# A change to a kernel

A Trainium2 kernel in Tile for eight cores. Each change is traced through the code before it is run; then its result is given, and at the end why.

## The inputs

From the reference program:

~~~python
kernel_name = 'mk_prb_d1_jaxref_r4_01b6f6'
~~~

The reference program's inputs, by name, type and shape, before any split over the cores:

~~~text
L0_attn_X: bfloat16 [8, 1024, 256]
L0_attn_W_Q: bfloat16 [8, 256, 32]
L0_attn_W_K: bfloat16 [8, 256, 32]
L0_attn_W_V: bfloat16 [8, 256, 32]
L0_attn_W_G: bfloat16 [256, 256]
L0_attn_W_O: bfloat16 [256, 256]
L0_attn_gn_weight: bfloat16 [256]
L0_attn_gn_bias: bfloat16 [256]
L0_ffn_w_gate: bfloat16 [704, 256]
L0_ffn_w_up: bfloat16 [704, 256]
L0_ffn_w_down: bfloat16 [256, 704]
~~~

## The kernel

This version passes the check below.

~~~python
import math
import ml_dtypes
import numpy as np
from concourse import bass, mybir
A = mybir.AluOpType
AF = mybir.ActivationFunctionType
dt = mybir.dt
AX = mybir.AxisListType
BF, F16, F32, I16 = dt.bfloat16, dt.float16, dt.float32, dt.int16
CORES = ("core_a", "core_b", "hbm")
def input_shard_spec():
    return {
        "L0_attn_X": (CORES, None, None),
        "L0_ffn_w_gate": (CORES, None),
        "L0_ffn_w_up": (CORES, None),
        "L0_ffn_w_down": (CORES, None),
    }
def _tables():
    d = 32
    gam = 1.0 - np.exp(np.linspace(math.log(1 / 32), math.log(1 / 128), 8))
    j = np.arange(16)
    zeta = (2.0 * j + 0.4 * d) / (1.4 * d)
    theta = 1.0 / 10000.0 ** (j / 16.0)
    i = np.arange(128)
    qc = np.zeros((256, 128))
    qs, kc, ks = qc.copy(), qc.copy(), qc.copy()
    tt = np.zeros((2, 128, 128))
    for h in range(8):
        for e in range(d):
            p, r = e // 2, h * 32 + e
            sg = -1.0 if e % 2 == 0 else 1.0
            up = gam[h] ** i * zeta[p] ** (i / 128.0)
            qc[r], qs[r] = up * np.cos(theta[p] * i), sg * up * np.sin(theta[p] * i)
            kc[r], ks[r] = np.cos(theta[p] * i) / up, sg * np.sin(theta[p] * i) / up
        for p in range(16):
            dec, ph = gam[h] ** 128 * zeta[p], 128.0 * theta[p]
            m, a = divmod(h * 32 + 2 * p, 128)
            tt[m, a, a] = dec * math.cos(ph)
            tt[m, a + 1, a] = dec * math.sin(ph)
            tt[m, a + 1, a + 1] = dec * math.cos(ph)
            tt[m, a, a + 1] = -dec * math.sin(ph)
    tab = np.stack([t.reshape(2, 128, 128).transpose(1, 0, 2) for t in (qc, qs, kc, ks)], 1)
    tab = np.ascontiguousarray(tab.reshape(128, 1024)).astype(np.float32)
    blk = np.kron(np.eye(4), np.ones((32, 32)))
    causal = (i[None, :] >= i[:, None]).astype(np.float32)
    cb = np.concatenate([np.eye(128), causal, blk, tt[0], tt[1]], 1)
    return tab, np.ascontiguousarray(cb).astype(ml_dtypes.bfloat16)
def kernel(tc, ins, outs):
    nc = tc.nc
    V, S, G, T = nc.vector, nc.scalar, nc.gpsimd, nc.tensor
    X = ins["L0_attn_X"]
    tab_d, cb_d = _tables()
    tab_d = nc.inline_tensor(tab_d, name="rot_tab")
    cb_d = nc.inline_tensor(cb_d, name="mat_tab")
    with (
        tc.tile_pool(name="c", bufs=1) as C,
        tc.tile_pool(name="w", bufs=2) as W,
        tc.tile_pool(name="mm", bufs=2, space=bass.MemoryType.PSUM) as PM,
        tc.tile_pool(name="gu", bufs=1, space=bass.MemoryType.PSUM) as PG,
        tc.tile_pool(name="tr", bufs=1, space=bass.MemoryType.PSUM) as PT,
        tc.tile_pool(name="po", bufs=1, space=bass.MemoryType.PSUM) as PO,
    ):
        wgu = C.tile([88, 2, 256], BF, name="wgu")
        wdn = C.tile([32, 704], BF, name="wdn")
        x = C.tile([128, 8, 256], BF, name="x")
        cb = C.tile([128, 5, 128], BF, name="cb")
        tab = C.tile([128, 4, 2, 128], F32, name="tab")
        wq, wk, wv, wg, wo = (C.tile([128, 2, 256], BF, name=n) for n in ("wq", "wk", "wv", "wg", "wo"))
        gn = C.tile([128, 4], BF, name="gn")
        nc.sync.dma_start(out=wgu[:, 0, :], in_=ins["L0_ffn_w_gate"][:, :])
        nc.scalar.dma_start(out=wgu[:, 1, :], in_=ins["L0_ffn_w_up"][:, :])
        nc.sync.dma_start(out=wdn[:], in_=ins["L0_ffn_w_down"][:, :])
        for t in range(4):
            nc.sync.dma_start(
                out=x[:, 2 * t : 2 * t + 2, :], in_=X[0, 256 * t : 256 * (t + 1), :].rearrange("(t p) e -> p t e", p=128)
            )
        nc.scalar.dma_start(out=cb[:], in_=cb_d[:, :].rearrange("p (a b) -> p a b", a=5))
        for w, n in ((wq, "Q"), (wk, "K"), (wv, "V")):
            src = ins["L0_attn_W_" + n][:, :, :].rearrange("h (b j) d -> j b h d", j=16)
            for k in range(2):
                for jj in range(8):
                    nc.scalar.dma_start(
                        out=w[16 * jj : 16 * jj + 16, k, :].rearrange("b (h d) -> b h d", h=8), in_=src[8 * k + jj]
                    )
        wgs = ins["L0_attn_W_G"][:, :].rearrange("(b j) n -> j b n", j=16)
        for k in range(2):
            nc.sync.dma_start(out=wg[:, k, :], in_=wgs[8 * k : 8 * k + 8])
        nc.sync.dma_start(out=wo[:], in_=ins["L0_attn_W_O"][:, :].rearrange("(k p) n -> p k n", p=128))
        nc.sync.dma_start(out=tab[:], in_=tab_d[:, :].rearrange("p (a m i) -> p a m i", a=4, m=2))
        with nc.allow_non_contiguous_dma("small"):
            nc.sync.dma_start(out=gn[:, 0:2], in_=ins["L0_attn_gn_weight"][:].rearrange("(k p) -> p k", p=128))
            nc.sync.dma_start(out=gn[:, 2:4], in_=ins["L0_attn_gn_bias"][:].rearrange("(k p) -> p k", p=128))
        ident, causal, blk = cb[:, 0, :], cb[:, 1, :], cb[:, 2, :]
        def quant(src, dst, P, g, nb, tag, deq):
            sc = W.tile([P, g, nb], F32, name="sc_" + tag)
            iv = W.tile([P, g, nb], BF, name="iv_" + tag)
            sb = W.tile([P, g, nb], BF, name="sb_" + tag)
            q = W.tile([P, g, 16, nb], F16, name="q_" + tag)
            V.tensor_reduce(
                out=sc[:], in_=src.rearrange("p g j b -> p g b j"), op=A.max, axis=AX.X, apply_absolute_value=True
            )
            V.tensor_scalar(
                out=sc[:], in0=sc[:], scalar1=2.0**14 / 6.0, scalar2=2.0**14 * 1e-12, op0=A.mult, op1=A.max
            )
            with nc.allow_low_precision("bf16 block scale"):
                V.reciprocal(out=iv[:], in_=sc[:])
            G.tensor_copy(out=sb[:], in_=sc[:])
            bc = lambda t: t[:].unsqueeze(2).broadcast_to([P, g, 16, nb])
            V.tensor_tensor(out=q[:], in0=src, in1=bc(iv), op=A.mult)
            qi = q[:].rearrange("p g j b -> p (g j b)").bitcast(I16)
            V.tensor_scalar(out=qi, in0=qi, scalar1=255.0, scalar2=None, op0=A.add)
            V.tensor_scalar(out=qi, in0=qi, scalar1=-512, scalar2=None, op0=A.bitwise_and)
            deq.tensor_tensor(out=dst, in0=q[:], in1=bc(sb), op=A.mult)
        wgq = C.tile([88, 2, 256], BF, name="wgq")
        wdq = C.tile([32, 704], BF, name="wdq")
        quant(
            wgu[:].rearrange("p g (b j) -> p g j b", j=16), wgq[:].rearrange("p g (j b) -> p g j b", j=16), 88, 2, 16, "w", V
        )
        quant(
            wdn[:].unsqueeze(1).rearrange("p g (b j) -> p g j b", j=16),
            wdq[:].unsqueeze(1).rearrange("p g (j b) -> p g j b", j=16),
            32, 1, 44, "d", V,
        )
        mine = C.tile([128, 544], BF, name="mine")
        V.memset(mine[64:128, 512:544], 0.0)
        pw = PT.tile([128, 1024], BF, name="trp")
        for g in range(2):
            for k in range(2):
                o = (2 * g + k) * 88
                T.transpose(out=pw[:, o : o + 88], in_=wgq[:, g, 128 * k : 128 * k + 128], identity=ident[:88, :88])
        for c in range(6):
            n = 128 if c < 5 else 64
            T.transpose(
                out=pw[:n, 352 + 32 * c : 384 + 32 * c], in_=wdq[:, 128 * c : 128 * c + n], identity=ident[:32, :32]
            )
        S.copy(out=mine[:, :512], in_=pw[:, :512])
        S.copy(out=mine[:64, 512:544], in_=pw[:64, 512:544])
        evg = C.tile([128, 4, 8, 88], BF, name="evg")
        evd = C.tile([128, 6, 8, 32], BF, name="evd")
        ev = [C.tile([128, 8, 256], BF, name=f"ev{t}") for t in range(8)]
        cc = tc.collective(
            replica_groups=[list(range(8))], shared_outs=[evg[:], evd[:]] + [e[:] for e in ev], sems=9
        )
        with cc as cc:
            inc = 0
            for g in range(4):
                inc += cc.remote_dma_broadcast_einops(
                    evg[:, g, :, :], mine[:, 88 * g : 88 * g + 88], remote_sem=cc.sems[8], repeat="R p f -> S p R f"
                )
            inc += cc.remote_dma_broadcast_einops(
                evd[:], mine[:, 352:544].rearrange("p (c n) -> p c n", c=6), remote_sem=cc.sems[8],
                repeat="R p c n -> S p c R n",
            )
            cc.wait_inc(cc.sems[8], inc, acquire=[evg[:], evd[:]])
            gT = evg[:].rearrange("p (g k) r f -> p g k (r f)", g=2)
            dT = evd[:].rearrange("p c r n -> p c (r n)")
            st = C.tile([128, 8, 6], F32, name="st")
            mv = C.tile([128, 8, 2], F32, name="mv")
            rs = C.tile([128, 8, 1], F32, name="rs")
            nm = C.tile([128, 8, 1], F32, name="nm")
            half = C.tile([128, 8], F32, name="half")
            V.memset(half[:], -0.5)
            xn = C.tile([128, 8, 256], BF, name="xn")
            xq = C.tile([128, 8, 256], BF, name="xq")
            xnT = C.tile([128, 2, 1024], BF, name="xnT")
            xqT = C.tile([128, 2, 1024], BF, name="xqT")
            jb = lambda ap: ap.rearrange("p t (j b) -> p t j b", j=16)
            for u in range(4):
                ts = slice(2 * u, 2 * u + 2)
                for t in range(2 * u, 2 * u + 2):
                    V.bn_stats(out=st[:, t, :], in_=x[:, t, :])
                    V.bn_aggr(out=mv[:, t, :], in_=st[:, t, :])
                V.tensor_scalar(out=rs[:, ts], in0=mv[:, ts, 1:2], scalar1=1e-5, scalar2=None, op0=A.add)
                G.tensor_tensor(out=rs[:, ts], in0=rs[:, ts], in1=half[:, ts].unsqueeze(2), op=A.pow)
                V.scalar_tensor_tensor(
                    out=nm[:, ts], in0=mv[:, ts, 0:1], scalar=-1.0, in1=rs[:, ts], op0=A.mult, op1=A.mult
                )
                for t in range(2 * u, 2 * u + 2):
                    S.activation(
                        out=xn[:, t, :].rearrange("p (j b) -> p j b", j=16),
                        in_=x[:, t, :].rearrange("p (b j) -> p j b", j=16),
                        func=AF.Identity, scale=rs[:, t], bias=nm[:, t],
                    )
                quant(jb(xn[:, ts, :]), jb(xq[:, ts, :]), 128, 2, 16, "x", G)
                for src, dstT in ((xn, xnT), (xq, xqT)):
                    p = PM.tile([128, 2, 2, 128], BF, name="mm")
                    for t in range(2):
                        for k in range(2):
                            T.transpose(out=p[:, k, t, :], in_=src[:, 2 * u + t, 128 * k : 128 * k + 128], identity=ident)
                    S.copy(
                        out=dstT[:, :, 256 * u : 256 * u + 256],
                        in_=p[:].rearrange("p k t f -> p k (t f)"),
                    )
            wqs = C.tile([128, 2, 256], BF, name="wqs")
            wks = C.tile([128, 2, 256], BF, name="wks")
            for w, ws in ((wq, wqs), (wk, wks)):
                a, b = (z[:].rearrange("p k (i two) -> p (k i) two", two=2) for z in (w, ws))
                G.tensor_copy(out=b[:, :, 0], in_=a[:, :, 1])
                G.tensor_copy(out=b[:, :, 1], in_=a[:, :, 0])
            wm = C.tile([128, 2, 8], F32, name="wm")
            wvc = C.tile([128, 2, 256], BF, name="wvc")
            wv4 = wv[:].rearrange("p k (h d) -> p k h d", h=8)
            V.tensor_reduce(out=wm[:], in_=wv4, op=A.add, axis=AX.X)
            G.tensor_scalar(out=wm[:], in0=wm[:], scalar1=1.0 / 32, scalar2=None, op0=A.mult)
            V.tensor_tensor(
                out=wvc[:].rearrange("p k (h d) -> p k h d", h=8), in0=wv4,
                in1=wm[:].unsqueeze(3).broadcast_to([128, 2, 8, 32]), op=A.subtract,
            )
            wow = C.tile([128, 2, 256], BF, name="wow")
            wob = C.tile([128, 2, 256], BF, name="wob")
            for k in range(2):
                G.tensor_scalar(out=wow[:, k, :], in0=wo[:, k, :], scalar1=gn[:, k : k + 1], scalar2=None, op0=A.mult)
                G.tensor_scalar(out=wob[:, k, :], in0=wo[:, k, :], scalar1=gn[:, 2 + k : 3 + k], scalar2=None, op0=A.mult)
            qT = C.tile([128, 2, 1024], BF, name="qT")
            kT = C.tile([128, 2, 1024], BF, name="kT")
            sgT = C.tile([128, 2, 1024], BF, name="sgT")
            vv = C.tile([128, 8, 256], BF, name="vv")
            for hf in range(2):
                tk = slice(512 * hf, 512 * hf + 512)
                for m in range(2):
                    ms = slice(128 * m, 128 * m + 128)
                    def proj(w):
                        p = PM.tile([128, 512], F32, name="mm")
                        for k in range(2):
                            T.matmul(out=p[:], lhsT=w[:, k, ms], rhs=xnT[:, k, tk], start=k == 0, stop=k == 1)
                        return p
                    for wa, wb, tb, dst in ((wq, wqs, 0, qT), (wk, wks, 2, kT)):
                        r1 = W.tile([128, 512], BF, name="r1")
                        r2 = W.tile([128, 512], BF, name="r2")
                        for w, r, ti in ((wa, r1, tb), (wb, r2, tb + 1)):
                            p = proj(w)
                            V.tensor_tensor(
                                out=r[:].rearrange("p (c i) -> p c i", c=4),
                                in0=p[:].rearrange("p (c i) -> p c i", c=4),
                                in1=tab[:, ti, m, :].unsqueeze(1).broadcast_to([128, 4, 128]), op=A.mult,
                            )
                        V.tensor_tensor(out=dst[:, m, tk], in0=r1[:], in1=r2[:], op=A.add)
                    p = proj(wg)
                    S.activation(out=sgT[:, m, tk], in_=p[:], func=AF.Silu)
                for u in range(2):
                    p = PM.tile([128, 2, 256], F32, name="mm")
                    for t in range(2):
                        tt = 4 * hf + 2 * u + t
                        for k in range(2):
                            T.matmul(
                                out=p[:, t, :], lhsT=xnT[:, k, 128 * tt : 128 * tt + 128], rhs=wvc[:, k, :],
                                start=k == 0, stop=k == 1,
                            )
                    S.copy(out=vv[:, 4 * hf + 2 * u : 4 * hf + 2 * u + 2, :], in_=p[:])
            zT = C.tile([128, 2, 1024], BF, name="zT")
            sbd = None
            for c in range(8):
                ck = slice(128 * c, 128 * c + 128)
                sT = W.tile([128, 4, 2, 128], BF, name="sT")
                p = PG.tile([128, 4, 512], F32, name="gu")
                for g in range(2):
                    for h in range(4):
                        hs = slice(32 * h, 32 * h + 32)
                        T.matmul(
                            out=p[:, h, 128 * g : 128 * g + 128], lhsT=kT[hs, g, ck], rhs=qT[hs, g, ck], start=True,
                            stop=True, tile_position=(32 * h, 0),
                        )
                V.tensor_tensor(
                    out=sT[:], in0=p[:, :, 0:256].rearrange("p h (g n) -> p h g n", g=2),
                    in1=causal.unsqueeze(1).unsqueeze(1).broadcast_to([128, 4, 2, 128]), op=A.mult,
                )
                y = PM.tile([128, 256], F32, name="mm")
                if c:
                    for m in range(2):
                        T.matmul(
                            out=y[:, 128 * m : 128 * m + 128], lhsT=qT[:, m, ck], rhs=sbd[:, m, :], start=m == 0,
                            stop=False, skip_group_check=True,
                        )
                for h in range(8):
                    T.matmul(
                        out=y[:, 32 * h : 32 * h + 32], lhsT=sT[:, h % 4, h // 4, :], rhs=vv[:, c, 32 * h : 32 * h + 32],
                        start=(not c) and h == 0, stop=h == 7, skip_group_check=True,
                    )
                ysb = W.tile([128, 256], BF, name="ysb")
                S.copy(out=ysb[:], in_=y[:])
                if c < 7:
                    p = PM.tile([128, 2, 128], F32, name="mm")
                    for m in range(2):
                        T.matmul(out=p[:, m, :], lhsT=kT[:, m, ck], rhs=cb[:, 3 + m, :], start=True, stop=True)
                    kk = W.tile([128, 2, 128], BF, name="kk")
                    S.copy(out=kk[:], in_=p[:])
                    p = PM.tile([128, 2, 128], F32, name="mm")
                    for m in range(2):
                        T.matmul(
                            out=p[:, m, :], lhsT=kk[:, m, :], rhs=vv[:, c, 128 * m : 128 * m + 128], start=True,
                            stop=c == 0,
                        )
                        if c:
                            T.matmul(out=p[:, m, :], lhsT=cb[:, 3 + m, :], rhs=sbd[:, m, :], start=False, stop=True)
                    sbd = W.tile([128, 2, 128], BF, name="sbd")
                    V.tensor_tensor(out=sbd[:], in0=p[:], in1=blk.unsqueeze(1).broadcast_to([128, 2, 128]), op=A.mult)
                ysq = W.tile([128, 256], F32, name="ysq")
                S.activation(out=ysq[:], in_=ysb[:], func=AF.Square)
                gs = W.tile([128, 8], F32, name="gs")
                V.tensor_reduce(out=gs[:], in_=ysq[:].rearrange("p (h d) -> p h d", h=8), op=A.add, axis=AX.X)
                G.tensor_scalar(out=gs[:], in0=gs[:], scalar1=1.0 / 32, scalar2=1e-5, op0=A.mult, op1=A.add)
                G.tensor_tensor(out=gs[:], in0=gs[:], in1=half[:], op=A.pow)
                yr = W.tile([128, 256], BF, name="yr")
                V.tensor_tensor(
                    out=yr[:].rearrange("p (h d) -> p h d", h=8), in0=ysb[:].rearrange("p (h d) -> p h d", h=8),
                    in1=gs[:].unsqueeze(2).broadcast_to([128, 8, 32]), op=A.mult,
                )
                p = PM.tile([128, 2, 128], BF, name="mm")
                for m in range(2):
                    T.transpose(out=p[:, m, :], in_=yr[:, 128 * m : 128 * m + 128], identity=ident)
                V.tensor_tensor(out=zT[:, :, ck], in0=p[:], in1=sgT[:, :, ck], op=A.mult)
            for c in range(8):
                ck = slice(128 * c, 128 * c + 128)
                gu = PG.tile([128, 4, 512], F32, name="gu")[:].rearrange("p a b -> p (a b)")
                for lo, hi in ((0, 512), (512, 704), (704, 1024), (1024, 1408)):
                    g, o = (0, 0) if lo < 704 else (1, 704)
                    for k in range(2):
                        T.matmul(
                            out=gu[:, lo:hi], lhsT=xqT[:, k, ck], rhs=gT[:, g, k, lo - o : hi - o], start=k == 0,
                            stop=k == 1, skip_group_check=True,
                        )
                sg = W.tile([128, 16, 44], BF, name="sg")
                hh = W.tile([128, 16, 44], BF, name="hh")
                S.activation(out=sg[:], in_=gu[:, 0:704].rearrange("p (b j) -> p j b", j=16), func=AF.Silu)
                V.tensor_tensor(
                    out=hh[:], in0=gu[:, 704:1408].rearrange("p (b j) -> p j b", j=16), in1=sg[:], op=A.mult
                )
                hq = W.tile([128, 16, 44], BF, name="hq")
                quant(hh[:].unsqueeze(1), hq[:].unsqueeze(1), 128, 1, 44, "h", G)
                hf = hq[:].rearrange("p j b -> p (j b)")
                p = PT.tile([128, 1024], BF, name="trp")
                for k in range(6):
                    n = 128 if k < 5 else 64
                    T.transpose(out=p[:n, 128 * k : 128 * k + 128], in_=hf[:, 128 * k : 128 * k + n], identity=ident)
                hT = W.tile([128, 6, 128], BF, name="hT")
                S.copy(out=hT[:, :5, :], in_=p[:, :640].rearrange("p (k f) -> p k f", k=5))
                S.copy(out=hT[:64, 5, :], in_=p[:64, 640:768])
                o = PO.tile([128, 256], F32, name="o")
                T.matmul(out=o[:], lhsT=ident, rhs=x[:, c, :], start=True, stop=False)
                for m in range(2):
                    T.matmul(out=o[:], lhsT=sgT[:, m, ck], rhs=wob[:, m, :], start=False, stop=False)
                    T.matmul(out=o[:], lhsT=zT[:, m, ck], rhs=wow[:, m, :], start=False, stop=False)
                for k in range(6):
                    n = 128 if k < 5 else 64
                    T.matmul(out=o[:], lhsT=hT[:n, k, :], rhs=dT[:n, k, :], start=False, stop=k == 5)
                ob = W.tile([128, 256], BF, name="ob")
                S.copy(out=ob[:], in_=o[:])
                i2 = cc.remote_dma_broadcast_einops(
                    ev[c][:], ob[:], remote_sem=cc.sems[c], repeat="R p f -> S p R f"
                )
                cc.wait_inc(cc.sems[c], i2, acquire=[ev[c][:]])
                nc.sync.dma_start(out=outs[0][:, ck, :].rearrange("r p e -> p r e"), in_=ev[c][:])
~~~

## The check

Each version is built for the chip and then run in the instruction-level simulator with its race detector on. The run must end, and the outputs must be finite and agree with the reference within bounds. A version can fail by a data race, a semaphore race, a deadlock, NaN or inf, wrong values, a read of memory that it has not written, or a refusal by the build. The simulator fills memory that was never written with NaN and refuses most reads of bytes that still belong to an earlier tile. Tile gives a tile its slot at its first write; tiles of one tag take their slots in the order in which the code first writes them, while other ready work may be reordered; a deadlock over slots is found when the kernel is built.

## Change 1, to the kernel above

~~~diff
--- before.py
+++ after.py
@@ -2,6 +2,7 @@
 import ml_dtypes
 import numpy as np
 from concourse import bass, mybir
+from concourse.libnrt import get_dma_mask_from_physical, logical_to_physical_core_id
 A = mybir.AluOpType
 AF = mybir.ActivationFunctionType
 dt = mybir.dt
@@ -39,11 +40,12 @@
             tt[m, a + 1, a] = dec * math.sin(ph)
             tt[m, a + 1, a + 1] = dec * math.cos(ph)
             tt[m, a, a + 1] = -dec * math.sin(ph)
-    tab = np.stack([t.reshape(2, 128, 128).transpose(1, 0, 2) for t in (qc, qs, kc, ks)], 1)
-    tab = np.ascontiguousarray(tab.reshape(128, 1024)).astype(np.float32)
+    tab = np.stack([t.reshape(2, 128, 128).transpose(1, 0, 2) for t in (qs, ks)], 1)
+    tab = np.ascontiguousarray(tab.reshape(128, 512)).astype(np.float32)
     blk = np.kron(np.eye(4), np.ones((32, 32)))
     causal = (i[None, :] >= i[:, None]).astype(np.float32)
-    cb = np.concatenate([np.eye(128), causal, blk, tt[0], tt[1]], 1)
+    cosb = [t.reshape(2, 128, 128)[m] for t in (qc, kc) for m in range(2)]
+    cb = np.concatenate([np.eye(128), causal, blk, tt[0], tt[1]] + cosb, 1)
     return tab, np.ascontiguousarray(cb).astype(ml_dtypes.bfloat16)
 def kernel(tc, ins, outs):
     nc = tc.nc
@@ -62,34 +64,30 @@
     ):
         wgu = C.tile([88, 2, 256], BF, name="wgu")
         wdn = C.tile([32, 704], BF, name="wdn")
-        x = C.tile([128, 8, 256], BF, name="x")
-        cb = C.tile([128, 5, 128], BF, name="cb")
-        tab = C.tile([128, 4, 2, 128], F32, name="tab")
-        wq, wk, wv, wg, wo = (C.tile([128, 2, 256], BF, name=n) for n in ("wq", "wk", "wv", "wg", "wo"))
+        x = [C.tile([128, 2, 256], BF, name=f"x{u}") for u in range(4)]
+        cb = C.tile([128, 9, 128], BF, name="cb")
+        tab = C.tile([128, 2, 2, 128], F32, name="tab")
+        wq, wk, wv = (C.tile([128, 8, 2, 32], BF, name=n) for n in ("wq", "wk", "wv"))
+        wg, wo = (C.tile([128, 2, 256], BF, name=n) for n in ("wg", "wo"))
         gn = C.tile([128, 4], BF, name="gn")
+        xs = [X[0, 256 * u : 256 * (u + 1), :].rearrange("(t p) e -> p t e", p=128) for u in range(4)]
         nc.sync.dma_start(out=wgu[:, 0, :], in_=ins["L0_ffn_w_gate"][:, :])
         nc.scalar.dma_start(out=wgu[:, 1, :], in_=ins["L0_ffn_w_up"][:, :])
-        nc.sync.dma_start(out=wdn[:], in_=ins["L0_ffn_w_down"][:, :])
-        for t in range(4):
-            nc.sync.dma_start(
-                out=x[:, 2 * t : 2 * t + 2, :], in_=X[0, 256 * t : 256 * (t + 1), :].rearrange("(t p) e -> p t e", p=128)
-            )
-        nc.scalar.dma_start(out=cb[:], in_=cb_d[:, :].rearrange("p (a b) -> p a b", a=5))
+        nc.sync.dma_start(out=x[0][:], in_=xs[0])
+        nc.scalar.dma_start(out=wdn[:], in_=ins["L0_ffn_w_down"][:, :])
+        nc.sync.dma_start(out=cb[:], in_=cb_d[:, :].rearrange("p (a b) -> p a b", a=9))
         for w, n in ((wq, "Q"), (wk, "K"), (wv, "V")):
-            src = ins["L0_attn_W_" + n][:, :, :].rearrange("h (b j) d -> j b h d", j=16)
-            for k in range(2):
-                for jj in range(8):
-                    nc.scalar.dma_start(
-                        out=w[16 * jj : 16 * jj + 16, k, :].rearrange("b (h d) -> b h d", h=8), in_=src[8 * k + jj]
-                    )
-        wgs = ins["L0_attn_W_G"][:, :].rearrange("(b j) n -> j b n", j=16)
-        for k in range(2):
-            nc.sync.dma_start(out=wg[:, k, :], in_=wgs[8 * k : 8 * k + 8])
-        nc.sync.dma_start(out=wo[:], in_=ins["L0_attn_W_O"][:, :].rearrange("(k p) n -> p k n", p=128))
-        nc.sync.dma_start(out=tab[:], in_=tab_d[:, :].rearrange("p (a m i) -> p a m i", a=4, m=2))
+            src = ins["L0_attn_W_" + n][:, :, :].rearrange("h (p k) d -> p h (k d)", k=2)
+            nc.scalar.dma_start(out=w[:].rearrange("p h k d -> p h (k d)"), in_=src)
+        nc.sync.dma_start(out=tab[:], in_=tab_d[:, :].rearrange("p (a m i) -> p a m i", a=2, m=2))
+        nc.sync.dma_start(out=x[1][:], in_=xs[1])
+        nc.sync.dma_start(out=wg[:], in_=ins["L0_attn_W_G"][:, :].rearrange("(p k) n -> p k n", k=2))
+        nc.sync.dma_start(out=x[2][:], in_=xs[2])
+        nc.sync.dma_start(out=x[3][:], in_=xs[3])
+        nc.gpsimd.dma_start(out=wo[:], in_=ins["L0_attn_W_O"][:, :].rearrange("(k p) n -> p k n", p=128))
         with nc.allow_non_contiguous_dma("small"):
-            nc.sync.dma_start(out=gn[:, 0:2], in_=ins["L0_attn_gn_weight"][:].rearrange("(k p) -> p k", p=128))
-            nc.sync.dma_start(out=gn[:, 2:4], in_=ins["L0_attn_gn_bias"][:].rearrange("(k p) -> p k", p=128))
+            nc.gpsimd.dma_start(out=gn[:, 0:2], in_=ins["L0_attn_gn_weight"][:].rearrange("(k p) -> p k", p=128))
+            nc.gpsimd.dma_start(out=gn[:, 2:4], in_=ins["L0_attn_gn_bias"][:].rearrange("(k p) -> p k", p=128))
         ident, causal, blk = cb[:, 0, :], cb[:, 1, :], cb[:, 2, :]
         def quant(src, dst, P, g, nb, tag, deq):
             sc = W.tile([P, g, nb], F32, name="sc_" + tag)
@@ -137,7 +135,7 @@
         S.copy(out=mine[:64, 512:544], in_=pw[:64, 512:544])
         evg = C.tile([128, 4, 8, 88], BF, name="evg")
         evd = C.tile([128, 6, 8, 32], BF, name="evd")
-        ev = [C.tile([128, 8, 256], BF, name=f"ev{t}") for t in range(8)]
+        ev = [C.tile([128, 7, 256], BF, name=f"ev{t}") for t in range(8)]
         cc = tc.collective(
             replica_groups=[list(range(8))], shared_outs=[evg[:], evd[:]] + [e[:] for e in ev], sems=9
         )
@@ -154,52 +152,15 @@
             cc.wait_inc(cc.sems[8], inc, acquire=[evg[:], evd[:]])
             gT = evg[:].rearrange("p (g k) r f -> p g k (r f)", g=2)
             dT = evd[:].rearrange("p c r n -> p c (r n)")
-            st = C.tile([128, 8, 6], F32, name="st")
-            mv = C.tile([128, 8, 2], F32, name="mv")
-            rs = C.tile([128, 8, 1], F32, name="rs")
-            nm = C.tile([128, 8, 1], F32, name="nm")
-            half = C.tile([128, 8], F32, name="half")
-            V.memset(half[:], -0.5)
-            xn = C.tile([128, 8, 256], BF, name="xn")
-            xq = C.tile([128, 8, 256], BF, name="xq")
-            xnT = C.tile([128, 2, 1024], BF, name="xnT")
-            xqT = C.tile([128, 2, 1024], BF, name="xqT")
-            jb = lambda ap: ap.rearrange("p t (j b) -> p t j b", j=16)
-            for u in range(4):
-                ts = slice(2 * u, 2 * u + 2)
-                for t in range(2 * u, 2 * u + 2):
-                    V.bn_stats(out=st[:, t, :], in_=x[:, t, :])
-                    V.bn_aggr(out=mv[:, t, :], in_=st[:, t, :])
-                V.tensor_scalar(out=rs[:, ts], in0=mv[:, ts, 1:2], scalar1=1e-5, scalar2=None, op0=A.add)
-                G.tensor_tensor(out=rs[:, ts], in0=rs[:, ts], in1=half[:, ts].unsqueeze(2), op=A.pow)
-                V.scalar_tensor_tensor(
-                    out=nm[:, ts], in0=mv[:, ts, 0:1], scalar=-1.0, in1=rs[:, ts], op0=A.mult, op1=A.mult
-                )
-                for t in range(2 * u, 2 * u + 2):
-                    S.activation(
-                        out=xn[:, t, :].rearrange("p (j b) -> p j b", j=16),
-                        in_=x[:, t, :].rearrange("p (b j) -> p j b", j=16),
-                        func=AF.Identity, scale=rs[:, t], bias=nm[:, t],
-                    )
-                quant(jb(xn[:, ts, :]), jb(xq[:, ts, :]), 128, 2, 16, "x", G)
-                for src, dstT in ((xn, xnT), (xq, xqT)):
-                    p = PM.tile([128, 2, 2, 128], BF, name="mm")
-                    for t in range(2):
-                        for k in range(2):
-                            T.transpose(out=p[:, k, t, :], in_=src[:, 2 * u + t, 128 * k : 128 * k + 128], identity=ident)
-                    S.copy(
-                        out=dstT[:, :, 256 * u : 256 * u + 256],
-                        in_=p[:].rearrange("p k t f -> p k (t f)"),
-                    )
-            wqs = C.tile([128, 2, 256], BF, name="wqs")
-            wks = C.tile([128, 2, 256], BF, name="wks")
+            wqs = C.tile([128, 8, 2, 32], BF, name="wqs")
+            wks = C.tile([128, 8, 2, 32], BF, name="wks")
             for w, ws in ((wq, wqs), (wk, wks)):
-                a, b = (z[:].rearrange("p k (i two) -> p (k i) two", two=2) for z in (w, ws))
+                a, b = (z[:].rearrange("p h k (i two) -> p (h k i) two", two=2) for z in (w, ws))
                 G.tensor_copy(out=b[:, :, 0], in_=a[:, :, 1])
                 G.tensor_copy(out=b[:, :, 1], in_=a[:, :, 0])
             wm = C.tile([128, 2, 8], F32, name="wm")
             wvc = C.tile([128, 2, 256], BF, name="wvc")
-            wv4 = wv[:].rearrange("p k (h d) -> p k h d", h=8)
+            wv4 = wv[:].rearrange("p h k d -> p k h d")
             V.tensor_reduce(out=wm[:], in_=wv4, op=A.add, axis=AX.X)
             G.tensor_scalar(out=wm[:], in0=wm[:], scalar1=1.0 / 32, scalar2=None, op0=A.mult)
             V.tensor_tensor(
@@ -211,106 +172,156 @@
             for k in range(2):
                 G.tensor_scalar(out=wow[:, k, :], in0=wo[:, k, :], scalar1=gn[:, k : k + 1], scalar2=None, op0=A.mult)
                 G.tensor_scalar(out=wob[:, k, :], in0=wo[:, k, :], scalar1=gn[:, 2 + k : 3 + k], scalar2=None, op0=A.mult)
-            qT = C.tile([128, 2, 1024], BF, name="qT")
-            kT = C.tile([128, 2, 1024], BF, name="kT")
-            sgT = C.tile([128, 2, 1024], BF, name="sgT")
-            vv = C.tile([128, 8, 256], BF, name="vv")
-            for hf in range(2):
-                tk = slice(512 * hf, 512 * hf + 512)
-                for m in range(2):
-                    ms = slice(128 * m, 128 * m + 128)
-                    def proj(w):
-                        p = PM.tile([128, 512], F32, name="mm")
+            half = C.tile([128, 16], F32, name="half")
+            G.memset(half[:], -0.5)
+            wgv = wg[:].rearrange("p k (h d) -> p h k d", h=8)
+            wsl = lambda w, k, m: w[:, 4 * m : 4 * m + 4, k, :]
+            jb = lambda ap: ap.rearrange("p t (j b) -> p t j b", j=16)
+            state = {"sbd": None}
+            grp = {}
+            def tokens(u):
+                st = W.tile([128, 2, 6], F32, name="st")
+                mv = W.tile([128, 2, 2], F32, name="mv")
+                rs = W.tile([128, 2, 1], F32, name="rs")
+                nm = W.tile([128, 2, 1], F32, name="nm")
+                xn = W.tile([128, 2, 256], BF, name="xn")
+                xq = W.tile([128, 2, 256], BF, name="xq")
+                xnT = W.tile([128, 2, 256], BF, name="xnT")
+                xqT = W.tile([128, 2, 256], BF, name="xqT")
+                for t in range(2):
+                    V.bn_stats(out=st[:, t, :], in_=x[u][:, t, :])
+                    V.bn_aggr(out=mv[:, t, :], in_=st[:, t, :])
+                V.tensor_scalar(out=rs[:], in0=mv[:, :, 1:2], scalar1=1e-5, scalar2=None, op0=A.add)
+                G.tensor_tensor(out=rs[:], in0=rs[:], in1=half[:, 0:2].unsqueeze(2), op=A.pow)
+                V.scalar_tensor_tensor(out=nm[:], in0=mv[:, :, 0:1], scalar=-1.0, in1=rs[:], op0=A.mult, op1=A.mult)
+                for t in range(2):
+                    S.activation(
+                        out=xn[:, t, :], in_=x[u][:, t, :], func=AF.Identity, scale=rs[:, t], bias=nm[:, t]
+                    )
+                quant(xn[:].rearrange("p t (b j) -> p t j b", j=16), jb(xq[:]), 128, 2, 16, "x", G)
+                xe = [[xn[:, t, k::2] for k in range(2)] for t in range(2)]
+                xj = [[xq[:, t, 128 * k : 128 * k + 128] for k in range(2)] for t in range(2)]
+                for src, dstT in ((xe, xnT), (xj, xqT)):
+                    p = PM.tile([128, 2, 2, 128], BF, name="mm")
+                    for t in range(2):
                         for k in range(2):
-                            T.matmul(out=p[:], lhsT=w[:, k, ms], rhs=xnT[:, k, tk], start=k == 0, stop=k == 1)
-                        return p
-                    for wa, wb, tb, dst in ((wq, wqs, 0, qT), (wk, wks, 2, kT)):
-                        r1 = W.tile([128, 512], BF, name="r1")
-                        r2 = W.tile([128, 512], BF, name="r2")
-                        for w, r, ti in ((wa, r1, tb), (wb, r2, tb + 1)):
-                            p = proj(w)
-                            V.tensor_tensor(
-                                out=r[:].rearrange("p (c i) -> p c i", c=4),
-                                in0=p[:].rearrange("p (c i) -> p c i", c=4),
-                                in1=tab[:, ti, m, :].unsqueeze(1).broadcast_to([128, 4, 128]), op=A.mult,
-                            )
-                        V.tensor_tensor(out=dst[:, m, tk], in0=r1[:], in1=r2[:], op=A.add)
-                    p = proj(wg)
-                    S.activation(out=sgT[:, m, tk], in_=p[:], func=AF.Silu)
-                for u in range(2):
+                            T.transpose(out=p[:, k, t, :], in_=src[t][k], identity=ident)
+                    S.copy(out=dstT[:], in_=p[:].rearrange("p k t f -> p k (t f)"))
+                qT = W.tile([128, 2, 256], BF, name="qT")
+                kT = W.tile([128, 2, 256], BF, name="kT")
+                sgT = W.tile([128, 2, 256], BF, name="sgT")
+                vv = W.tile([128, 2, 256], BF, name="vv")
+                def proj(w):
                     p = PM.tile([128, 2, 256], F32, name="mm")
-                    for t in range(2):
-                        tt = 4 * hf + 2 * u + t
+                    for m in range(2):
                         for k in range(2):
                             T.matmul(
-                                out=p[:, t, :], lhsT=xnT[:, k, 128 * tt : 128 * tt + 128], rhs=wvc[:, k, :],
-                                start=k == 0, stop=k == 1,
+                                out=p[:, m, :], lhsT=wsl(w, k, m), rhs=xnT[:, k, :], start=k == 0,
+                                stop=k == 1,
                             )
-                    S.copy(out=vv[:, 4 * hf + 2 * u : 4 * hf + 2 * u + 2, :], in_=p[:])
-            zT = C.tile([128, 2, 1024], BF, name="zT")
-            sbd = None
-            for c in range(8):
-                ck = slice(128 * c, 128 * c + 128)
-                sT = W.tile([128, 4, 2, 128], BF, name="sT")
-                p = PG.tile([128, 4, 512], F32, name="gu")
-                for g in range(2):
-                    for h in range(4):
-                        hs = slice(32 * h, 32 * h + 32)
+                    return p
+                ch = lambda t: t[:].rearrange("p m (c i) -> p m c i", c=2)
+                for wa, wb, ti, dst in ((wq, wqs, 0, qT), (wk, wks, 1, kT)):
+                    r0 = W.tile([128, 2, 256], BF, name="r0")
+                    r1 = W.tile([128, 2, 256], BF, name="r1")
+                    r2 = W.tile([128, 2, 256], BF, name="r2")
+                    S.copy(out=r0[:], in_=proj(wa)[:])
+                    p = proj(wb)
+                    V.tensor_tensor(
+                        out=ch(r2), in0=ch(p), in1=tab[:, ti].unsqueeze(2).broadcast_to([128, 2, 2, 128]), op=A.mult
+                    )
+                    V.tensor_tensor(
+                        out=ch(r1), in0=ch(r0),
+                        in1=cb[:, 5 + 2 * ti : 7 + 2 * ti, :].unsqueeze(2).broadcast_to([128, 2, 2, 128]), op=A.mult,
+                    )
+                    V.tensor_tensor(out=dst[:], in0=r1[:], in1=r2[:], op=A.add)
+                S.activation(out=sgT[:], in_=proj(wgv)[:], func=AF.Silu)
+                p = PM.tile([128, 2, 256], F32, name="mm")
+                for t in range(2):
+                    for k in range(2):
                         T.matmul(
-                            out=p[:, h, 128 * g : 128 * g + 128], lhsT=kT[hs, g, ck], rhs=qT[hs, g, ck], start=True,
-                            stop=True, tile_position=(32 * h, 0),
-                        )
+                            out=p[:, t, :], lhsT=xnT[:, k, 128 * t : 128 * t + 128], rhs=wvc[:, k, :], start=k == 0,
+                            stop=k == 1,
+                        )
+                S.copy(out=vv[:], in_=p[:])
+                grp[u] = qT, kT, sgT, vv, xqT
+            def retention(u):
+                qT, kT, sgT, vv, _ = grp[u]
+                ysb = W.tile([128, 2, 256], BF, name="ysb")
+                for i in range(2):
+                    c = 2 * u + i
+                    ck = slice(128 * i, 128 * i + 128)
+                    sbd = state["sbd"]
+                    sR = W.tile([128, 4, 2, 128], BF, name="sR")
+                    sT = W.tile([128, 4, 2, 128], BF, name="sT")
+                    p = PG.tile([128, 4, 512], F32, name="gu")
+                    for g in range(2):
+                        for h in range(4):
+                            hs = slice(32 * h, 32 * h + 32)
+                            T.matmul(
+                                out=p[:, h, 128 * g : 128 * g + 128], lhsT=kT[hs, g, ck], rhs=qT[hs, g, ck],
+                                start=True, stop=True, tile_position=(32 * h, 0),
+                            )
+                    S.copy(out=sR[:], in_=p[:, :, 0:256].rearrange("p h (g n) -> p h g n", g=2))
+                    G.affine_select(
+                        out=sT[:], in_=sR[:], pattern=[[0, 8], [1, 128]], compare_op=A.is_ge, fill=0.0, base=0,
+                        channel_multiplier=-1,
+                    )
+                    y = PM.tile([128, 256], F32, name="mm")
+                    if c:
+                        for m in range(2):
+                            T.matmul(
+                                out=y[:, 128 * m : 128 * m + 128], lhsT=qT[:, m, ck], rhs=sbd[:, m, :], start=m == 0,
+                                stop=False, skip_group_check=True,
+                            )
+                    for h in range(8):
+                        T.matmul(
+                            out=y[:, 32 * h : 32 * h + 32], lhsT=sT[:, h % 4, h // 4, :],
+                            rhs=vv[:, i, 32 * h : 32 * h + 32], start=(not c) and h == 0, stop=h == 7,
+                            skip_group_check=True,
+                        )
+                    S.copy(out=ysb[:, i, :], in_=y[:])
+                    if c < 7:
+                        p = PM.tile([128, 2, 128], F32, name="mm")
+                        for m in range(2):
+                            T.matmul(out=p[:, m, :], lhsT=kT[:, m, ck], rhs=cb[:, 3 + m, :], start=True, stop=True)
+                        kk = W.tile([128, 2, 128], BF, name="kk")
+                        S.copy(out=kk[:], in_=p[:])
+                        p = PM.tile([128, 2, 128], F32, name="mm")
+                        for m in range(2):
+                            T.matmul(
+                                out=p[:, m, :], lhsT=kk[:, m, :], rhs=vv[:, i, 128 * m : 128 * m + 128], start=True,
+                                stop=c == 0,
+                            )
+                            if c:
+                                T.matmul(out=p[:, m, :], lhsT=cb[:, 3 + m, :], rhs=sbd[:, m, :], start=False, stop=True)
+                        sbd = W.tile([128, 2, 128], BF, name="sbd")
+                        V.tensor_tensor(
+                            out=sbd[:], in0=p[:], in1=blk.unsqueeze(1).broadcast_to([128, 2, 128]), op=A.mult
+                        )
+                        state["sbd"] = sbd
+                ysq = W.tile([128, 2, 256], F32, name="ysq")
+                S.activation(out=ysq[:], in_=ysb[:], func=AF.Square)
+                gs = W.tile([128, 2, 8], F32, name="gs")
+                h8 = lambda t: t[:].rearrange("p t (h d) -> p t h d", h=8)
+                V.tensor_reduce(out=gs[:], in_=h8(ysq), op=A.add, axis=AX.X)
+                G.tensor_scalar(out=gs[:], in0=gs[:], scalar1=1.0 / 32, scalar2=1e-5, op0=A.mult, op1=A.add)
+                G.tensor_tensor(out=gs[:], in0=gs[:], in1=half[:].rearrange("p (t h) -> p t h", t=2), op=A.pow)
+                yr = W.tile([128, 2, 256], BF, name="yr")
                 V.tensor_tensor(
-                    out=sT[:], in0=p[:, :, 0:256].rearrange("p h (g n) -> p h g n", g=2),
-                    in1=causal.unsqueeze(1).unsqueeze(1).broadcast_to([128, 4, 2, 128]), op=A.mult,
+                    out=h8(yr), in0=h8(ysb), in1=gs[:].unsqueeze(3).broadcast_to([128, 2, 8, 32]), op=A.mult
                 )
-                y = PM.tile([128, 256], F32, name="mm")
-                if c:
+                p = PM.tile([128, 2, 2, 128], BF, name="mm")
+                for i in range(2):
                     for m in range(2):
-                        T.matmul(
-                            out=y[:, 128 * m : 128 * m + 128], lhsT=qT[:, m, ck], rhs=sbd[:, m, :], start=m == 0,
-                            stop=False, skip_group_check=True,
-                        )
-                for h in range(8):
-                    T.matmul(
-                        out=y[:, 32 * h : 32 * h + 32], lhsT=sT[:, h % 4, h // 4, :], rhs=vv[:, c, 32 * h : 32 * h + 32],
-                        start=(not c) and h == 0, stop=h == 7, skip_group_check=True,
-                    )
-                ysb = W.tile([128, 256], BF, name="ysb")
-                S.copy(out=ysb[:], in_=y[:])
-                if c < 7:
-                    p = PM.tile([128, 2, 128], F32, name="mm")
-                    for m in range(2):
-                        T.matmul(out=p[:, m, :], lhsT=kT[:, m, ck], rhs=cb[:, 3 + m, :], start=True, stop=True)
-                    kk = W.tile([128, 2, 128], BF, name="kk")
-                    S.copy(out=kk[:], in_=p[:])
-                    p = PM.tile([128, 2, 128], F32, name="mm")
-                    for m in range(2):
-                        T.matmul(
-                            out=p[:, m, :], lhsT=kk[:, m, :], rhs=vv[:, c, 128 * m : 128 * m + 128], start=True,
-                            stop=c == 0,
-                        )
-                        if c:
-                            T.matmul(out=p[:, m, :], lhsT=cb[:, 3 + m, :], rhs=sbd[:, m, :], start=False, stop=True)
-                    sbd = W.tile([128, 2, 128], BF, name="sbd")
-                    V.tensor_tensor(out=sbd[:], in0=p[:], in1=blk.unsqueeze(1).broadcast_to([128, 2, 128]), op=A.mult)
-                ysq = W.tile([128, 256], F32, name="ysq")
-                S.activation(out=ysq[:], in_=ysb[:], func=AF.Square)
-                gs = W.tile([128, 8], F32, name="gs")
-                V.tensor_reduce(out=gs[:], in_=ysq[:].rearrange("p (h d) -> p h d", h=8), op=A.add, axis=AX.X)
-                G.tensor_scalar(out=gs[:], in0=gs[:], scalar1=1.0 / 32, scalar2=1e-5, op0=A.mult, op1=A.add)
-                G.tensor_tensor(out=gs[:], in0=gs[:], in1=half[:], op=A.pow)
-                yr = W.tile([128, 256], BF, name="yr")
-                V.tensor_tensor(
-                    out=yr[:].rearrange("p (h d) -> p h d", h=8), in0=ysb[:].rearrange("p (h d) -> p h d", h=8),
-                    in1=gs[:].unsqueeze(2).broadcast_to([128, 8, 32]), op=A.mult,
-                )
-                p = PM.tile([128, 2, 128], BF, name="mm")
-                for m in range(2):
-                    T.transpose(out=p[:, m, :], in_=yr[:, 128 * m : 128 * m + 128], identity=ident)
-                V.tensor_tensor(out=zT[:, :, ck], in0=p[:], in1=sgT[:, :, ck], op=A.mult)
-            for c in range(8):
-                ck = slice(128 * c, 128 * c + 128)
+                        T.transpose(out=p[:, m, i, :], in_=yr[:, i, 128 * m : 128 * m + 128], identity=ident)
+                zT = W.tile([128, 2, 256], BF, name="zT")
+                V.tensor_tensor(out=zT[:], in0=p[:].rearrange("p m i f -> p m (i f)"), in1=sgT[:], op=A.mult)
+                grp[u] += (zT,)
+            def ffn(c):
+                u, i = divmod(c, 2)
+                _, _, sgT, _, xqT, zT = grp[u]
+                ck = slice(128 * i, 128 * i + 128)
                 gu = PG.tile([128, 4, 512], F32, name="gu")[:].rearrange("p a b -> p (a b)")
                 for lo, hi in ((0, 512), (512, 704), (704, 1024), (1024, 1408)):
                     g, o = (0, 0) if lo < 704 else (1, 704)
@@ -336,7 +347,7 @@
                 S.copy(out=hT[:, :5, :], in_=p[:, :640].rearrange("p (k f) -> p k f", k=5))
                 S.copy(out=hT[:64, 5, :], in_=p[:64, 640:768])
                 o = PO.tile([128, 256], F32, name="o")
-                T.matmul(out=o[:], lhsT=ident, rhs=x[:, c, :], start=True, stop=False)
+                T.matmul(out=o[:], lhsT=ident, rhs=x[u][:, i, :], start=True, stop=False)
                 for m in range(2):
                     T.matmul(out=o[:], lhsT=sgT[:, m, ck], rhs=wob[:, m, :], start=False, stop=False)
                     T.matmul(out=o[:], lhsT=zT[:, m, ck], rhs=wow[:, m, :], start=False, stop=False)
@@ -345,8 +356,27 @@
                     T.matmul(out=o[:], lhsT=hT[:n, k, :], rhs=dT[:n, k, :], start=False, stop=k == 5)
                 ob = W.tile([128, 256], BF, name="ob")
                 S.copy(out=ob[:], in_=o[:])
-                i2 = cc.remote_dma_broadcast_einops(
-                    ev[c][:], ob[:], remote_sem=cc.sems[c], repeat="R p f -> S p R f"
-                )
-                cc.wait_inc(cc.sems[c], i2, acquire=[ev[c][:]])
-                nc.sync.dma_start(out=outs[0][:, ck, :].rearrange("r p e -> p r e"), in_=ev[c][:])
+                gather(c, ob)
+            def gather(c, ob):
+                rows = outs[0][:, 128 * c : 128 * c + 128, :].rearrange("r p e -> p r e")
+                for arm in tc.SwitchCoreId([mybir.EngineType.Pool, mybir.EngineType.SP], n=256):
+                    rank = arm.logical % 8
+                    chip = [logical_to_physical_core_id(arm.logical - rank + r, arm.node_id_4) for r in range(8)]
+                    if rank:
+                        cc.remote_dma(
+                            ev[c][:, rank - 1, :], ob[:], remote_sem=cc.sems[c], pid=chip[0] % 8,
+                            routing_id=arm.pa.rid, dma_engine_mask=get_dma_mask_from_physical(chip[rank], chip[0]),
+                        )
+                    else:
+                        n = sum(get_dma_mask_from_physical(chip[r], chip[0]).bit_count() for r in range(1, 8))
+                        cc.wait_inc(cc.sems[c], n, acquire=[ev[c][:]])
+                        nc.sync.dma_start(out=rows[:, 0:1, :], in_=ob[:].unsqueeze(1))
+                        nc.sync.dma_start(out=rows[:, 1:8, :], in_=ev[c][:])
+            tokens(0)
+            tokens(1)
+            for u in range(4):
+                retention(u)
+                if u + 2 < 4:
+                    tokens(u + 2)
+                ffn(2 * u)
+                ffn(2 * u + 1)
~~~

### Trace

1. Hunks in order.
- Import of two core-id helpers.
- `tab` keeps sines only (512 columns). The cosines move to bf16 blocks 5 to 8 of `cb`.
- `x` becomes four tiles; `wq`, `wk`, `wv` become `[128, 8, 2, 32]` with one DMA each. `wg` rows become `(p k)`. `wo` and `gn` load from the Pool queue.
- `ev` shrinks from 8 rows to 7.
- Normalisation, projections, retention and FFN become `tokens`, `retention` and `ffn`. Their `C` tiles become `W` tiles (2 slots per tag).
- Causal multiply becomes a ScalarE copy into `sR` plus `G.affine_select`.
- The output broadcast becomes `gather`: ranks 1 to 7 send to rank 0, and rank 0 stores.

2. Does the contraction order still match? `"h (p k) d -> p h (k d)"` puts weight row 2p+k at partition p, half k. `wg` uses `"(p k) n -> p k n"`, the same rows. The activation side is `xn[:, t, k::2]`; after transposition, partition p holds feature 2p+k. They agree. `wsl(w, k, m)` takes heads 4m to 4m+3, giving 4·32 = 128 columns in order h·32+d, the row order of `_tables`. `wv4` views `p h k d` as `p k h d`, so `wvc[:, k, :]` follows the same rows.

3. Does the quantised branch still match the FFN weights? `xn` is now in natural order, and `quant` receives it as `"p t (b j) -> p t j b"`. Its destination `jb(xq[:])` is in j-b order. `wgq` was written in j-b order and is transposed in halves 128k, as `xj` is. Nothing is permuted.

4. The rotary tables. `cosb` order is qc m0, qc m1, kc m0, kc m1. `cb[:, 5 + 2 * ti : 7 + 2 * ti, :]` gives blocks 5,6 for ti=0 and 7,8 for ti=1. `tab[:, ti]` is `[128, 2, 128]`: qs, then ks. The broadcasts form `[128, 2, 2, 128]` against `ch(...)`, whose dims are m, c, i. `r0` and the cosines are now bf16. That adds two roundings of about 0.4 percent at most to a term that was already stored as bf16 in `r1`. The largest decay factor is about 0.969^-127 · 3.5, near 200, well inside bf16 range. This is a small numeric cost.

5. Is the mask right? With `base=0`, `channel_multiplier=-1` and pattern `[[0, 8], [1, 128]]`, the value is n - p, kept where n >= p. The `causal` of the removed multiply is `i[None, :] >= i[:, None]`, the same set. `sR` and `sT` are SBUF tiles, so Pool touches no PSUM; the Trainium skill's PSUM page forbids that access. The PSUM read is the ScalarE copy, which is legal.

6. PSUM. Banks: `mm` 2, `gu` 4, `trp` 1, `o` 1, total 8. `proj` fills `[128, 2, 256]` fp32 = 2048 bytes, one bank. For m=1, `start` clears the bank's bits, but the m=0 pair has already finished, so its data stays. In retention, head h goes to bank h of `gu` at row tile 32h, so different row tiles never share a bank. For `y` with c>=1, only m=0 starts; the m=1 columns find clear bits and overwrite, then the heads add. At c=0, h=0 starts and the others overwrite clear columns.

7. Slots over the new order: tokens 0, tokens 1, retention 0, tokens 2, ffn 0, ffn 1, retention 1, tokens 3, and so on. Tags `xqT` and `sgT` hold groups 0 and 1. The third `xqT`, from `tokens(2)`, needs group 0's slot, which `ffn(0)` and `ffn(1)` still read, and both are written later in the code. Is that a cycle? `ffn` needs `gu`, `trp`, `o`, and W tags `sg`, `hh`, `hq`, `*_h`, `hT`, `ob`. None is first written by `tokens(2)`.
While waiting, `tokens(2)` can hold one `mm` slot (the `xj` transposes waiting on `xqT`) and the other (`proj(wgv)` waiting on `sgT`). `ffn` uses no `mm`. So `ffn(0)` and `ffn(1)` are ready work that can go ahead; they release the slots, and `tokens(2)` resumes before retention 1 needs `mm`.

8. Other tags. `qT`, `kT` and `vv` of group 2 need only retention 0, which is earlier. `zT` of group 2 needs ffn 0 and 1, earlier than retention 2. `sbd` at c=2 reuses c=0's slot, whose readers are both at c=1. In the last trip, c=7 reads the `sbd` of c=6 and allocates none.

9. Are all new buffers written before being read? `half` is memset on Pool across 16 columns; `half[:, 0:2]` and the `(t h)` view stay inside. `ysb[:, i, :]` is written for i=0,1 before `Square`. `wqs` gets both parities from `"p (h k i) two"`. `grp[u]` has five entries at `retention` and six at `ffn`, unpacked in matching order. `hT` rows 64 to 127 of block 5 stay unread.

10. `gather`. Rank r from 1 to 7 writes `ev[c][:, rank - 1, :]`, slots 0 to 6, disjoint. Each tile is used for one c only, so no reuse can race. Rank 0 waits on `cc.sems[c]` for the sum of mask bit counts over exactly those seven senders, using the same function and argument order as the sends. One increment per chosen engine would make that an exact total, so no subset can satisfy it. The Trainium skill's DMA page describes one strongly ordered increment per participating engine. The helper's own accounting is not printed. The acquire covers all of `ev[c]`, and SP then reads it. Rank 0's own row comes from `ob`, and rows 1 to 7 from `ev`, so output r holds rank r.

11. Reuse of `ob` (2 slots): at c=2 the copy must wait for the c=0 reader, the remote send or rank 0's SP read. Both lie inside arms that Tile tracks. On ranks 1 to 7 `outs[0]` is no longer written. Whether the check reads their copies is not shown; each core formerly stored the identical full output, so a replicated result read from rank 0 would be complete.

12. Weighing. Layouts, masks, banks and slots close. The slot ordering of step 7 is closed by `ffn` sharing no tag with the blocked work. The riskiest access is rank 0's read of `ev[c]`, closed by `cc.wait_inc(cc.sems[c], n, acquire=[ev[c][:]])`. Residual doubt lies in the unwritten outputs of ranks 1 to 7 and in the increment count. The forecast is a pass.

Verdict before the run: it passes the check (chance of passing: 69 in 100).

### Result

The version was refused by the build.

~~~text
AssertionError: matmul: the stationary operand (lhsT) lowers to [[512, 128], [64, 4], [1, 32]], which must be a [K, M] pattern with exactly one free dimension (got 3 dims including the partition dim); slice or rearrange lhsT so its free dims merge (the compiler back end: "RHS AP can only have one free dimension")
~~~

## Trying a fix

The message refuses a matmul whose stationary operand has two free dimensions. Change 1 made `wq` `[128, 8, 2, 32]`, and `wsl(w, k, m)` takes heads 4m to 4m+3 of one k: 512 elements per partition, head step 2·32 = 64 for 4 heads, element step 1 for 32. That is `[[512, 128], [64, 4], [1, 32]]`; a step of 64 after runs of 32 cannot merge. Step 2 counted 128 columns without their steps. `wk`, `wqs` and `wks` have the same slip. The operand needs 128 columns per k that merge into one free dimension, as 128 adjacent columns do. Pool copies into k-major tiles supply them and keep each weight's single DMA; the swapped copies can write that layout directly. `wg` is already k-major, so it goes in unviewed.

~~~diff
--- before.py
+++ after.py
@@ -153,10 +153,11 @@
             gT = evg[:].rearrange("p (g k) r f -> p g k (r f)", g=2)
             dT = evd[:].rearrange("p c r n -> p c (r n)")
-            wqs = C.tile([128, 8, 2, 32], BF, name="wqs")
-            wks = C.tile([128, 8, 2, 32], BF, name="wks")
-            for w, ws in ((wq, wqs), (wk, wks)):
-                a, b = (z[:].rearrange("p h k (i two) -> p (h k i) two", two=2) for z in (w, ws))
-                G.tensor_copy(out=b[:, :, 0], in_=a[:, :, 1])
-                G.tensor_copy(out=b[:, :, 1], in_=a[:, :, 0])
+            wqp, wkp, wqs, wks = (C.tile([128, 2, 256], BF, name=n) for n in ("wqp", "wkp", "wqs", "wks"))
+            for w, wp, ws in ((wq, wqp, wqs), (wk, wkp, wks)):
+                G.tensor_copy(out=wp[:].rearrange("p k (h d) -> p h k d", h=8), in_=w[:])
+                a = w[:].rearrange("p h k (i two) -> p h k i two", two=2)
+                b = ws[:].rearrange("p k (h i two) -> p h k i two", h=8, two=2)
+                G.tensor_copy(out=b[:, :, :, :, 0], in_=a[:, :, :, :, 1])
+                G.tensor_copy(out=b[:, :, :, :, 1], in_=a[:, :, :, :, 0])
             wm = C.tile([128, 2, 8], F32, name="wm")
             wvc = C.tile([128, 2, 256], BF, name="wvc")
@@ -175,6 +176,5 @@
             half = C.tile([128, 16], F32, name="half")
             G.memset(half[:], -0.5)
-            wgv = wg[:].rearrange("p k (h d) -> p h k d", h=8)
-            wsl = lambda w, k, m: w[:, 4 * m : 4 * m + 4, k, :]
+            wsl = lambda w, k, m: w[:, k, 128 * m : 128 * m + 128]
             jb = lambda ap: ap.rearrange("p t (j b) -> p t j b", j=16)
             state = {"sbd": None}
@@ -222,5 +222,5 @@
                     return p
                 ch = lambda t: t[:].rearrange("p m (c i) -> p m c i", c=2)
-                for wa, wb, ti, dst in ((wq, wqs, 0, qT), (wk, wks, 1, kT)):
+                for wa, wb, ti, dst in ((wqp, wqs, 0, qT), (wkp, wks, 1, kT)):
                     r0 = W.tile([128, 2, 256], BF, name="r0")
                     r1 = W.tile([128, 2, 256], BF, name="r1")
@@ -236,5 +236,5 @@
                     )
                     V.tensor_tensor(out=dst[:], in0=r1[:], in1=r2[:], op=A.add)
-                S.activation(out=sgT[:], in_=proj(wgv)[:], func=AF.Silu)
+                S.activation(out=sgT[:], in_=proj(wg)[:], func=AF.Silu)
                 p = PM.tile([128, 2, 256], F32, name="mm")
                 for t in range(2):
~~~

Every `wsl` operand now has 128 partitions and one free run of 128 adjacent elements. The two added tiles cost 2 KiB per partition, and the copies use at most three free dimensions. The refusal came at the first projection, so it may hide later faults: the `affine_select` pattern of 8 by 128 against a `[128, 4, 2, 128]` tile, or the remote increment count in `gather`. Those weigh more than the copies. Chance of passing: 64 in 100.

The patched version passed the check.

The patched version passed, which confirms the operand fault and clears the forecast's doubts about the mask pattern and the increment count for this check, not for a chip, where it was not run. "The refusal came at the first projection" is likely but not shown: the message names no line. The patch cures the fault. It gives up two 1 KiB tiles per partition and adds two Pool copies. Passing `wg` unviewed was not tested alone.

## Why change 1 failed

The build's own message gives the rule: counted after merging, the stationary operand may have one free dimension. Two free dims merge when the outer step equals the inner step times the inner count; in `wq` that would be 1·32 = 32, and the head step was 64.

Before the change, the 16-partition DMAs wrote each weight straight into a `[128, 2, 256]` tile, so `lhsT=w[:, k, ms]` was one run. `wgv` would merge: its head step is 32 over runs of 32. The contraction rows of the change were sound.

On a chip. The build refuses this version, so no program exists and nothing reaches a chip.

The trace in hindsight. Step 2 went wrong. It wrote that `wsl(w, k, m)` gives "4·32 = 128 columns in order h·32+d" and stopped at the order of the values, as if the right order made a legal stationary operand.

Step 12 inherited this: it wrote that "Layouts, masks, banks and slots close", and its residual doubts concerned `gather`, while no step had tested the free dims of the new stationary operands. The patched version kept `gather` as it was and passed, so neither doubt decided the check.

Step 4's size holds: with head 0's 0.96875 and the smallest `zeta` of 0.286, the reciprocal of `up` at i=127 is about 56 · 3.5, near 195, so "near 200" stands. Step 6's bank total of 8 recounts correctly.

To carry over. When a weight tile's layout changes to suit its DMA, write out the [step, count] pairs of each matmul `lhsT` slice: the free dims must merge into one, so each outer step must equal the inner step times the inner count.
